# A change to a kernel

A Trainium2 kernel in raw Bass. Each change is traced through the code before it is run; then its result is given, and at the end why.

## The kernel

This version passes the check below. Parts that the changes do not touch are left out, as marked.

~~~python
from contextlib import ExitStack
import numpy as np
import concourse.bass as bass
from concourse import mybir
ALU = mybir.AluOpType
ACT = mybir.ActivationFunctionType
F32 = mybir.dt.float32
AX_X = mybir.AxisListType.X
P = 128
EPS = 1e-5
GROUP = 4
ONE = 1
TWO = 2
LAST_STAGE = 7
def wide(ap, axis, n):
    shape = list(ap.shape)
    shape[axis] = n
    return ap.broadcast_to(shape)
class Parts:
    pass
class Chain:
    def __init__(self, eng, sem, before=0, length=None):
        self.eng, self.sem, self.before, self.length, self.n = eng, sem, before, length, 0
    def __call__(self, ins):
        self.n += 1
        ins.then_inc(self.sem, 1)
        self.eng.wait_ge(self.sem, self.before + self.n)
    def close(self):
        assert self.length == self.n, (self.length, self.n)
def decoder(nc, d, out):
    B, T, D = d["x"].shape
    NG = B // GROUP
    GT = GROUP * T
    KD = D // P
    NKV = d["ctx_768"].shape[1]
    DC = d["ctx_768"].shape[2]
    KB = 125
    NJ = NKV // KB
    C1 = DC - P
    XH, XD = 16, D // 16
# ... lines 41 to 43 left out
    AH, AD = 8, 64
    E = 8
    SLOTS = 2 * P
    HALVES = (2 * B * T - E) // P + E
    PAIRED = HALVES // 2
    NT = PAIRED + E // 2
    ctx = ExitStack()
    with ctx:
# ... lines 52 to 54 left out
        def sem(name):
            stage_sems.append(nc.alloc_semaphore(name=name))
            return stage_sems[-1]
        counts = []
        def count(name, start=ONE):
            counts.append((sem(name), start))
# ... lines 61 to 71 left out
        psum = ctx.enter_context(nc.psum_tensor("banks", [P, 8, 512], F32))
        bank = [psum[:, i, :] for i in range(8)]
        x = sb("x_res", [T, B, D])
        mv = sb("x_mean_var", [T, B, 2])
        rstd = sb("x_rstd", [T, B])
        ident = sb("ident", [P, P])
        norm_tmp = sb("norm_tmp", [T, 3, B])
        stat6 = sb("stat6", [T, B, 6])
# ... lines 80 to 90 left out
        xa = []
# ... lines 92 to 100 left out
        xa[0].wo = sb("x0_wo", [P, KD, D])
        xa[0].bv = sb("x0_bv", [P, KD])
        xa[1].gb = sb("x1_gb", [P, 8])
        xa[1].b_wide = sb("x1_b_wide", [P, 4, P])
# ... lines 105 to 117 left out
        w.bq = first_stage("w_bq", [P, 4])
        w.bk = first_stage("w_bk", [P, 4])
        w.bv = first_stage("w_bv", [P, 4])
        w.bo = first_stage("w_bo", [T, D])
# ... lines 122 to 142 stand in the diff
            (w.ln_g[:], rows(d["L0_attn_ln_gamma"], T)),
            (w.ln_b[:], rows(d["L0_attn_ln_beta"], T)),
            (xa[0].wo[:], d["L0_xWo_T"].rearrange("(k p) n -> p k n", p=P)),
            (xa[0].bv[:], d["L0_xattn_bv"].rearrange("(k p) -> p k", p=P)),
            (xa[0].post[:], rows(d["L0_xattn_bo"], T)),
        ]
        later_loads = [
# ... lines 150 to 163 left out
            (w.ln_gb[:, 0:KD], cols(d["L1_attn_ln_g"], KD)),
            (w.ln_gb[:, KD:2 * KD], cols(d["L1_attn_ln_b"], KD)),
# ... lines 166 to 170 left out
            (xa[1].post[:], rows(d["L1_xattn_bv"], T)),
            (xa[1].gb[:, 0:KD], cols(d["L1_xattn_norm_g"], KD)),
            (xa[1].gb[:, KD:2 * KD], cols(d["L1_xattn_norm_b"], KD)),
            (xa[1].gb[:, 4:5], cols(d["L1_xattn_tnorm_g"][0:P], 1)),
            (xa[1].gb[0:C1, 5:6], d["L1_xattn_tnorm_g"][P:DC].rearrange("(p a) -> p a", a=1)),
            (xa[1].gb[:, 6:7], cols(d["L1_xattn_tnorm_b"][0:P], 1)),
            (xa[1].gb[0:C1, 7:8], d["L1_xattn_tnorm_b"][P:DC].rearrange("(p a) -> p a", a=1)),
# ... lines 178 to 208 stand in the diff
                made(pool.memset(ident[:], 0.0))
                made(pool.affine_select(out=ident[:], in_=ident[:], compare_op=ALU.not_equal, fill=1.0,
                                        base=0, pattern=[[-1, P]], channel_multiplier=1))
                for n in range(2):
# ... lines 213 to 237 stand in the diff
                pool.tensor_scalar(w.ln_b_wide[:, k, :], ident[:, 0:T], 0.0,
                                   w.ln_gb[:, KD + k:KD + k + 1], ALU.mult, ALU.add).then_inc(wide_ready, 1)
# ... lines 240 to 243 left out
        def fold_pe(pe, wide_ready, folded_ps):
            pe.wait_ge(later, later_n)
# ... lines 246 to 284 left out
        BY_HEAD = 2 * 2 * KD * 2
        def weight_by_head(act, i):
            n, k, h, query = i // 8, i // 4 % 2, i // 2 % 2, i % 2
            if i == 0:
                act.wait_ge(later, later_n)
                act.activation(xa[0].bq[:], xa[0].bq[:], ACT.Copy, scale=XD ** -0.5)
            src, dst = (xa[n].wq, xa[n].wqh) if query else (xa[n].wk, xa[n].wkh)
            parts = src[:, k, :].rearrange("c (p h d) -> c h d p", h=2, d=XD)
            act.activation(dst[:, k, h, :].rearrange("c (d p) -> c d p", d=XD), parts[:, h], ACT.Copy,
                           scale=XD ** -0.5 if query else 1.0)
# ... lines 295 to 303 left out
        def make_rstd_dve(dve, chain, std_ready, std_asked, stats, rs, tmp, double, six=None, width=D):
            if six is not None:
                mean_var(dve, chain, six, stats, tmp, width)
            chain(dve.tensor_scalar(tmp[:, 0, :], stats[:, :, 1], 1.0 + EPS if double else 1.0,
                                    EPS * EPS if double else EPS, ALU.mult, ALU.add))
            dve.sem_inc(std_asked, 1)
            dve.wait_ge(std_ready, 1)
            chain(dve.reciprocal(tmp[:, 2, :], tmp[:, 1, :]))
            chain(dve.tensor_tensor(tmp[:, 1, :], tmp[:, 2, :], tmp[:, 2, :], ALU.mult))
            chain(dve.tensor_tensor(tmp[:, 1, :], tmp[:, 1, :], tmp[:, 0, :], ALU.mult))
            chain(dve.tensor_scalar(tmp[:, 1, :], tmp[:, 1, :], -0.5, 1.5, ALU.mult, ALU.add))
            chain(dve.tensor_tensor(rs, tmp[:, 2, :], tmp[:, 1, :], ALU.mult))
        def make_rstd_act(act, std_ready, std_asked, tmp):
            act.wait_ge(std_asked, 1)
            act.activation(tmp[:, 1, :], tmp[:, 0, :], ACT.Sqrt).then_inc(std_ready, 1)
# ... lines 319 to 324 left out
        env = Parts()
        env.keep = keep
        env.nc, env.d, env.B, env.T, env.D, env.NG, env.GT, env.KD = (
            nc, d, B, T, D, NG, GT, KD)
        env.NKV, env.DC, env.KB, env.NJ, env.C1, env.XH, env.XD, env.AH = (
            NKV, DC, KB, NJ, C1, XH, XD, AH)
        env.AD, env.E, env.bank, env.x, env.mv, env.rstd, env.ident, env.norm_tmp = (
            AD, E, bank, x, mv, rstd, ident, norm_tmp)
        env.stat6, env.scratch, env.w, env.xa, env.sem, env.count, env.start_counts = (
            stat6, scratch, w, xa, sem, count, start_counts)
        env.psum, env.XU, env.SU, env.HALF = psum, XU, SU, HALF
        env.residual_stats, env.make_rstd_dve, env.make_rstd_act = (
            residual_stats, make_rstd_dve, make_rstd_act)
        env.k_halves = nc.dram_tensor("k_halves", [B, 2, 2, P, NKV + 1], F32, kind="Internal").ap()
        env.v_rows = nc.dram_tensor("v_rows", [B, P, NJ * XH * (XD + 1)], F32, kind="Internal").ap()
        env.q_halves = nc.dram_tensor("q_halves", [2, 2, 2, P, T], F32, kind="Internal").ap()
        env.x_rows = nc.dram_tensor("x_rows", [ONE + B * T, D], F32, kind="Internal").ap()
        env.y_rows = nc.dram_tensor("y_rows", [ONE + 2 * B * T + (NT + PAIRED) * P, D], F32, kind="Internal").ap()
        env.out = out
        env.cstat = cstat
        env.cmv, env.crstd, env.VH = cmv, crstd, XD + 1
# ... lines 346 to 351 stand in the diff
                  gated_attention, lambda e: cross_attention(e, 1), lambda e: experts(e, 1)]
        for stage in stages[:LAST_STAGE]:
            stage(env)
# ... lines 355 to 357 left out
def self_attention(e):
    nc, sem, bank, x, mv, rstd, ident, w = e.nc, e.sem, e.bank, e.x, e.mv, e.rstd, e.ident, e.w
    T, D, B, NG, GT, KD, H, HD = e.T, e.D, e.B, e.NG, e.GT, e.KD, e.AH, e.AD
    UNITS = GROUP * 2
    HU = H // 2
    SCORE = (0, 6)
    TURNED, PV = bank[2], bank[3]
    psum, PAIR = e.psum, 2
    JOB = (bank[4], bank[5])
# ... lines 367 to 369 left out
    OWN = {0: ("v", 2), 1: ("v", 3)}
    NEXT = {0: (("xT", 0),), 1: (("xT", 1),),
# ... lines 372 to 377 stand in the diff
            return st.enter_context(nc.sbuf_tensor(name, shape, F32))
        y_all, y_stat = e.keep.y, e.keep.y_stat
        xn = sb("sa_xn", [T, GROUP, D])
        xnT = sb("sa_xnT", [P, 2, KD, GT])
        qT = sb("sa_qT", [P, 2, 4, GT])
        kT = sb("sa_kT", [P, 2, 4, GT])
# ... lines 384 to 388 left out
        oT = sb("sa_oT", [P, 2, 4, T])
        crows = sb("sa_ctx_rows", [e.KB, CROWS, e.NJ, e.DC])
# ... lines 391 to 396 stand in the diff
        q_ps, k_ps = count("sa_q_ps"), count("sa_k_ps")
        q_ready, k_ready = count("sa_q_ready"), count("sa_k_ready")
# ... lines 399 to 409 left out
        c_loaded, c_read = [flag(f"sa_ctx_loaded{r}") for r in range(CROWS)], count("sa_ctx_read")
# ... lines 411 to 415 left out
        def unit(n):
            return divmod(n, UNITS)
        e.start_counts()
# ... lines 419 to 425 stand in the diff
                        sp.dma_start(crows[at, b % CROWS], rows_of[at]).then_inc(c_loaded[b % CROWS], 16)
            @block.tensor
            def _(pe):
                def job(g, j, n):
                    r = g % 2
                    to = JOB[n % 2]
# ... lines 432 to 438 left out
                    if j in ("q", "k"):
                        wt, done, ready, to = (w.q, q_ps, q_ready, JOB[0]) if j == "q" else \
# ... lines 441 to 443 left out
                        else:
                            pe.wait_ge(ready, ONE + g * 4 + n)
# ... lines 446 to 451 left out
                    if j == "v":
                        if n == 0:
                            pe.wait_ge(q_ready, ONE + g * 4 + 4)
                        elif n == 1:
                            pe.wait_ge(k_ready, ONE + g * 4 + 4)
# ... lines 457 to 464 left out
                def scores(g, u):
                    r = g % 2
                    s, part = divmod(u, 2)
                    if u == 0:
                        pe.wait_ge(q_ready, ONE + g * 4 + 4)
                        pe.wait_ge(k_ready, ONE + g * 4 + 4)
                    pe.wait_ge(shifted, ONE + least(g * UNITS + u - 1))
# ... lines 472 to 480 left out
                def turn_prob(g, u):
                    pe.wait_ge(weighed, ONE + g * UNITS + u + 1)
                    pe.wait_ge(pT_ready, ONE + g * UNITS + u)
# ... lines 484 to 486 left out
                def values(g, u):
                    r = g % 2
                    s, part = divmod(u, 2)
                    if part == 0:
                        pe.wait_ge(v_dve if s % 2 else v_act, ONE + g * 2 + s // 2 + 1)
                    pe.wait_ge(pT_ready, ONE + g * UNITS + u + 1)
                    pe.wait_ge(oT_ready, ONE + g * UNITS + u)
                    for i in range(PAIR):
                        for odd in range(2):
                            last = pe.matmul(PV[odd * HD:(odd + 1) * HD, i * T:(i + 1) * T],
                                             v[:, r, s, 2 * (PAIR * part + i) + odd, :],
                                             probT[:, u % 2, odd * PAIR + i, :], start=True, stop=True)
                    last.then_inc(pv_ps, 1)
                def project(g, s):
                    to = JOB[Y[s]]
                    if s == 3:
                        pe.wait_ge(v_dve, ONE + least(min(g + 1, NG - 1) * 2 + 1))
                    elif g + 1 < NG:
                        pe.wait_ge(k_ready if s == 2 else q_ready, ONE + (g + 1) * 4 + (1, 3, 4)[s])
                    pe.wait_ge(oT_ready, ONE + g * UNITS + 2 * s + 2)
                    pe.wait_ge(y_done, ONE + g * GROUP + s)
                    for k in range(4):
# ... lines 509 to 518 stand in the diff
                    turn_prob(g, u)
                    if n + 2 < NG * UNITS:
                        scores(*unit(n + 2))
# ... lines 522 to 525 left out
                        job(*j)
                    if u % 2 == 0 and n > 0:
                        project(*divmod(n // 2 - 1, GROUP))
# ... lines 529 to 535 stand in the diff
                        act.wait_ge(xT_ps, ONE + g * KD + n + 1)
                        act.wait_ge(v_ps, ONE + least((g - 1) * GROUP))
                        act.activation(xnT[:, r, n, :], JOB[n][:, 0:GT], ACT.Copy).then_inc(xT_ready, 1)
                    if j == "q":
                        act.wait_ge(q_ps, ONE + g * 4 + n + 1)
# ... lines 541 to 546 stand in the diff
                        act.activation(v[:, r, n, :, 0:HD], JOB[0][0:T, :].rearrange("t (h e) -> t h e", e=HD),
                                       ACT.Copy).then_inc(v_act, 1)
                def exp(g, u):
                    act.wait_ge(shifted, ONE + g * UNITS + u + 1)
                    act.activation(prob[:, u % 2], prob[:, u % 2], ACT.Exp, scale=HD ** -0.5).then_inc(exp_done, 1)
                def copy_probT(g, u):
                    act.wait_ge(pT_ps, ONE + g * UNITS + u + 1)
                    act.wait_ge(pv_ps, ONE + least(g * UNITS + u - 1))
                    act.activation(probT[:, u % 2].rearrange("t a b -> t (a b)"), TURNED[0:T, 0:HU * T],
                                   ACT.Copy).then_inc(pT_ready, 1)
                def copy_oT(g, u):
                    s, part = divmod(u, 2)
                    act.wait_ge(pv_ps, ONE + g * UNITS + u + 1)
                    act.wait_ge(y_ps, ONE + least(g * GROUP + s - 1))
# ... lines 561 to 566 stand in the diff
                for n in range(NG * UNITS):
                    g, u = unit(n)
                    if n > 0:
                        copy_oT(*unit(n - 1))
                    copy_probT(g, u)
                    if n + 2 < NG * UNITS:
# ... lines 573 to 585 stand in the diff
                    dve.tensor_scalar(xn[:, s, :], x[:, b, :], mv[:, b, 0:1], rstd[:, b:b + 1],
# ... lines 587 to 593 stand in the diff
                                          ALU.add).then_inc(k_ready, 1)
                    if j == "v" and n % 2 == 1:
                        dve.wait_ge(v_ps, ONE + g * GROUP + n + 1)
                        dve.wait_ge(pv_ps, ONE + least(g * UNITS - UNITS))
                        dve.tensor_copy(v[:, r, n, :, 0:HD], JOB[1][0:T, :].rearrange("t (h e) -> t h e", e=HD))\
                           .then_inc(v_dve, 1)
                def shift(g, u):
                    dve.wait_ge(s_ps, ONE + g * UNITS + u + 1)
# ... lines 602 to 605 left out
                    dve.wait_ge(mx_done, ONE + g * UNITS + u + 1)
                    dve.wait_ge(pT_ps, ONE + least(g * UNITS + u - 1))
                    dve.tensor_tensor(prob[:, u % 2].rearrange("t (o i) k -> t o i k", o=2), sc,
                                      wide(m4.unsqueeze(3), 3, T), ALU.subtract).then_inc(shifted, 1)
                def weigh(g, u):
                    dve.wait_ge(exp_done, ONE + g * UNITS + u + 1)
                    dve.tensor_reduce(total[:, u % 2, 0, :], prob[:, u % 2], AX_X, ALU.add).then_inc(summed, 1)
                    dve.wait_ge(summed, ONE + (g * UNITS + u) * 2 + 1)
                    dve.reciprocal(total[:, u % 2, 1, :], total[:, u % 2, 0, :]).then_inc(summed, 1)
                    dve.wait_ge(summed, ONE + (g * UNITS + u) * 2 + 2)
                    dve.tensor_tensor(prob[:, u % 2], prob[:, u % 2], wide(total[:, u % 2, 1, :].unsqueeze(2), 2, T),
                                      ALU.mult).then_inc(weighed, 1)
                def keep_y(g, s):
                    b = g * GROUP + s
                    dve.wait_ge(y_ps, ONE + b + 1)
                    dve.tensor_tensor(y_all[:, b, :], JOB[Y[s]][0:T, 0:D], w.bo[:], ALU.add).then_inc(y_done, 1)
                    dve.wait_ge(y_done, ONE + b + 1)
                    dve.memset(e.scratch[0:T, s % GROUP:s % GROUP + 1], 0.0)
                    dve.bn_stats(y_stat[:, b, :], y_all[:, b, :])
                def context_stats(g, s):
                    dve.wait_ge(c_loaded[s % CROWS], (g * (GROUP // CROWS) + s // CROWS) * 32 + 32)
                    dve.memset(e.scratch[:, s:s + 1], 0.0)
                    for j in range(e.NJ):
                        last = dve.bn_stats(e.cstat[:, (g * GROUP + s) * e.NJ + j, :], crows[:, s % CROWS, j, :])
# ... lines 630 to 641 stand in the diff
                    if u % 2 == 1 and n > 1:
                        keep_y(*divmod(n // 2 - 1, GROUP))
                    if n + 1 < NG * UNITS:
                        weigh(*unit(n + 1))
                    if n + 2 < NG * UNITS:
# ... lines 647 to 654 left out
def context_writer(e, layer, first, n, tag, sb):
    nc, sem, bank, ident, d = e.nc, e.sem, e.bank, e.ident, e.d
    H, HD, KB, NJ, NKV, DC, C1, VH = e.XH, e.XD, e.KB, e.NJ, e.NKV, e.DC, e.C1, e.VH
    D = e.D
# ... lines 659 to 662 left out
    TURNED = 4 if layer == 0 else 2
# ... lines 664 to 671 left out
    preset = sem(tag + "preset")
    ctx_loaded = [sem(f"{tag}ctx_loaded{r}") for r in range(LOADS)]
    k_stored, v_stored = [sem(tag + "k_even"), sem(tag + "k_odd")], [sem(tag + "v_even"), sem(tag + "v_odd")]
    cn_ready, cT_ps, cT_ready = e.count(tag + "cn_ready"), e.count(tag + "cT_ps"), e.count(tag + "cT_ready")
    k_ps, k_high, k_low = e.count(tag + "k_ps"), e.count(tag + "k_high"), e.count(tag + "k_low")
# ... lines 677 to 730 left out
    def project(pe, i):
# ... lines 732 to 735 left out
        for m in range(2):
# ... lines 737 to 740 left out
            last.then_inc(k_ps, 1)
        for js, to, done, ready in ((range(2), V01[i % 2], v01_ps, v01_ready),
                                    (range(2, NJ), V2[i % 2], v2_ps, v2_ready)):
            pe.wait_ge(ready, ONE + least(i - 1))
# ... lines 745 to 761 left out
    def copy_cT(act, i):
        for k in range(2):
            act.wait_ge(cT_ps, ONE + 2 * i + k + 1)
            act.wait_ge(v2_ps, ONE + least(i - 1))
            act.activation(ctxT[:, i % TURNED, k, :], TURN[k][:, 0:NKV], ACT.Copy).then_inc(cT_ready, 1)
    def scalar(act, i):
# ... lines 768 to 774 left out
        for m in range(2):
            act.wait_ge(k_ps, ONE + 2 * i + m + 1)
            if i >= 2:
                act.wait_ge(k_stored[i % 2], 16 * (i // 2))
            act.activation(halves[:, i % 2, m, 0, 0:NKV], KEYS[m][:, 0:NKV], ACT.Identity,
                           bias=a.bk[:, m:m + 1]).then_inc(k_high, 1)
# ... lines 781 to 823 left out
def project_context(e):
    nc, sem, bank = e.nc, e.sem, e.bank
    B = e.B
    with ExitStack() as st:
# ... lines 828 to 831 left out
        fold_chain, c_chain, c_asked, c_std = sem("p0_fold"), sem("p0_c_chain"), sem("p0_c_asked"), sem("p0_c_std")
        wide_ready, folded_ps = sem("p0_wide_ready"), sem("p0_folded_ps")
        y_asked, y_std, y_chain = sem("p0_y_asked"), sem("p0_y_std"), sem("p0_y_chain")
        factors_ready, moved, rested = sem("p0_factors_ready"), sem("p0_moved"), sem("p0_rested")
        y_all, y_mv, y_rstd, y_tmp, y_stat, coef = (
            e.keep.y, e.keep.y_mv, e.keep.y_rstd, e.keep.y_tmp, e.keep.y_stat, e.keep.coef)
        x, mv, rstd, w, NG = e.x, e.mv, e.rstd, e.w, e.NG
# ... lines 839 to 841 left out
        with nc.Block() as block:
            @block.sync
            def _(sp):
                c.sync(sp)
                c.stored(sp)
            @block.gpsimd
            def _(pool):
                e.fold_wide(pool, wide_ready)
            @block.tensor
            def _(pe):
                for i in range(B):
                    c.tensor(pe, i)
                    if i == FOLD:
                        e.fold_pe(pe, wide_ready, folded_ps)
            @block.scalar
            def _(act):
                def move(b):
                    act.activation(y_all[:, b, :], y_all[:, b, :], ACT.Identity, bias=coef[:, 2, b:b + 1],
                                   scale=y_rstd[:, b:b + 1]).then_inc(moved, 1)
                    act.activation(x[:, b, :], x[:, b, :], ACT.Identity, bias=coef[:, 1, b:b + 1],
                                   scale=coef[:, 0, b:b + 1]).then_inc(moved, 1)
                for i in range(B):
                    c.scalar(act, i)
                    if i == 0:
                        e.make_rstd_act(act, y_std, y_asked, y_tmp)
                    if i == MOVE:
                        act.wait_ge(factors_ready, 1)
                    if MOVE <= i < MOVE + B // 2:
                        move(2 * (i - MOVE))
                        move(2 * (i - MOVE) + 1)
                    if i == ASK:
                        e.make_rstd_act(act, c_std, c_asked, ctmp)
            @block.vector
            def _(dve):
                def factors():
                    chain = Chain(dve, y_chain)
# ... lines 878 to 896 left out
                for i in range(B):
# ... lines 898 to 903 left out
                    if i == ASK:
                        chain = Chain(dve, c_chain)
# ... lines 906 to 908 left out
def cross_attention(e, layer):
    nc, sem, psum, bank, x, mv, rstd, ident, d = e.nc, e.sem, e.psum, e.bank, e.x, e.mv, e.rstd, e.ident, e.d
    T, D, B, NG, KD, H, HD = e.T, e.D, e.B, e.NG, e.KD, e.XH, e.XD
    KB, NJ, NKV = e.KB, e.NJ, e.NKV
# ... lines 913 to 916 left out
    PV, JOB = bank[6], bank[7]
# ... lines 918 to 928 left out
    with ExitStack() as st:
# ... lines 930 to 933 left out
        def flag(name):
            return sem(n_ + name)
# ... lines 936 to 951 left out
        std_asked, std_ready, pre = flag("std_asked"), flag("std_ready"), flag("pre")
# ... lines 953 to 971 left out
        with nc.Block() as block:
# ... lines 973 to 1151 left out
            def _(act):
# ... lines 1153 to 1170 left out
                def copy_o4(g, u):
# ... lines 1172 to 1174 left out
                    act.activation(o4T[:, s % 2, q, :], PV[:, 0:T], ACT.Copy).then_inc(o4_ready, 1)
# ... lines 1176 to 1203 left out
            def _(pool):
                def make_diag(g, u):
                    pool.wait_ge(max_done, ONE + g * (2 * NU) + 2 * (u + 1))
                    pool.wait_ge(st_ps, ONE + since(g, NU * NJ, NJ * (u - RING + 1)))
                    pool.tensor_tensor(diag[:, u % RING], wide(ident[0:T, 0:T].unsqueeze(1), 1, HU),
                                      wide(mx[:, u % RING, :].unsqueeze(2), 2, T), ALU.mult).then_inc(diag_ready, 1)
                def add_post(g, s):
                    b = g * GROUP + s
                    pool.wait_ge(xn_ready, ONE + b + 1)
                    pool.tensor_tensor(x[:, b, :], x[:, b, :], a.post[:], ALU.add).then_inc(x_post, 1)
# ... lines 1214 to 1226 left out
            def _(dve):
                dve.memset(v[:, :, VROW:], 0.0).then_inc(made, 1)
                chain = Chain(dve, pre)
# ... lines 1230 to 1303 left out
def experts(e, layer):
    nc, sem, bank, x, mv, rstd, ident, d = e.nc, e.sem, e.bank, e.x, e.mv, e.rstd, e.ident, e.d
    T, D, B, NG, GT, KD, E = e.T, e.D, e.B, e.NG, e.GT, e.KD, e.E
# ... lines 1307 to 1313 left out
    NT, PAIRED = e.NT, e.PAIRED
# ... lines 1315 to 1318 left out
    PARTS = 4
    with ExitStack() as st:
# ... lines 1321 to 1324 left out
        def flag(name):
            return sem(n_ + name)
# ... lines 1327 to 1330 left out
        gate_loads, std_asked, std_ready, pre = flag("gate_loads"), flag("std_asked"), flag("std_ready"), flag("pre")
# ... lines 1332 to 1336 left out
        listed, x_loaded = flag("listed"), [flag("x_even"), flag("x_odd")]
# ... lines 1338 to 1360 left out
        with ExitStack() as inner:
# ... lines 1362 to 1388 left out
            per = 2 * B // PARTS
# ... lines 1390 to 1395 left out
            with nc.Block() as block:
                @block.sync
                def _(sp):
                    gate = d["L0_ffn_gate_w"] if layer == 0 else d["router_T"]
                    with nc.allow_non_contiguous_dma(reason="eight columns of the gate"):
                        sp.dma_start(gw[:], gate.rearrange("(k p) n -> p k n", p=P)).then_inc(gate_loads, 16)
                    if with_bias:
                        sp.dma_start(gb[:], d["L0_ffn_gate_b"].partition_broadcast(T)).then_inc(gate_loads, 16)
                    sp.wait_ge(const_made, 7)
                    sp.dma_start(e.x_rows[0:ONE], zero[:]).then_inc(rows_out, 16)
                    for g in range(NG):
                        sp.wait_ge(xn_ready, ONE + g * GROUP + GROUP)
                        sp.dma_start(e.x_rows[ONE + g * GT:ONE + (g + 1) * GT].rearrange("(s t) c -> t s c", t=T),
                                     xn[:, g * GROUP:(g + 1) * GROUP, :]).then_inc(rows_out, 16)
                    sp.wait_ge(owned, 1)
                    load_weights(sp, 0, 0)
                    sp.wait_ge(rows_out, 16 * (NG + 1))
                @block.gpsimd
                def _(pool):
                    made = Chain(pool, const_made)
                    made(pool.iota(iota_i[:], pattern=[[1, NI]], base=0, channel_multiplier=0))
                    made(pool.memset(ones[:], 1.0))
                    made(pool.memset(before[:], 1.0))
                    made(pool.affine_select(out=before[:], in_=before[:], compare_op=ALU.is_gt, fill=0.0,
                                            base=0, pattern=[[1, T]], channel_multiplier=-1))
                    made(pool.iota(row_i[:], pattern=[[B * T, 2], [T, B]], base=ONE, channel_multiplier=1))
                    made(pool.iota(spare_i[:], pattern=[[P, NQ]], base=ONE + 2 * B * T, channel_multiplier=1))
                    made(pool.memset(zero[:], 0.0))
                    pool.wait_ge(listed, 1)
                    pool.wait_ge(rows_out, 16 * (NG + 1))
                    for n in range(2):
                        for j in range(NS):
                            gather(pool, n, j)
                @block.tensor
                def _(pe):
# ... lines 1431 to 1461 left out
                    for n in range(2 * B):
                        part, m = divmod(n, per)
# ... lines 1464 to 1470 left out
                def _(act):
                    e.make_rstd_act(act, std_ready, std_asked, e.norm_tmp)
                    for g in range(NG):
                        for k in range(KD):
                            act.wait_ge(xT_ps, ONE + g * KD + k + 1)
                            if g >= 2:
                                act.wait_ge(logit_ps, ONE + g - 1)
                            act.activation(xTg[:, g % 2, k, :], bank[g % 2 * KD + k][:, 0:GT], ACT.Copy)\
                               .then_inc(xT_ready, 1)
                    act.wait_ge(exp_asked, 1)
                    act.activation(top[:, 2, :], top[:, 2, :], ACT.Exp).then_inc(exp_done, 1)
                @block.vector
                def _(dve):
                    chain = Chain(dve, pre)
# ... lines 1485 to 1638 left out
        with nc.Block() as block:
# ... lines 1640 to 1665 left out
            def _(sp):
                def weights(n, i, r):
                    sp.wait_ge(y_ready, TWO + n - 1)
                    load_weights(sp, n, r)
                def tile(n, i, r):
                    if after(n, i, r):
                        weights(*after(n, i, r))
                all_tiles(sp, tile)
# ... lines 1674 to 1707 left out
            def _(act):
# ... lines 1709 to 1714 left out
                def tile(n, i, r):
                    width = halves(n) * P
                    for f in range(NF):
                        act.wait_ge(up_ps, ONE + n * NF + f + 1)
                        act.wait_ge(down_ps, ONE + n)
                        if layer == 0:
                            act.activation(hT[:, f, 0:width], bank[1 + f % 3][:, 0:width], ACT.Gelu,
                                           bias=b1[:, r, f:f + 1]).then_inc(h_raw, 1)
# ... lines 1723 to 1729 left out
            def _(dve):
                def tile(n, i, r):
                    width = halves(n) * P
                    if layer == 1:
                        for f in range(NF):
                            dve.wait_ge(h_raw, ONE + n * NF + f + 1)
                            dve.tensor_tensor(hT[:, f, 0:width], hT[:, f, 0:width], hT[:, f, 0:width], ALU.mult)\
                               .then_inc(h_ready, 1)
                    dve.wait_ge(down_ps, ONE + n + 1)
                    dve.wait_ge(y_free, TWO + n - 1)
                    for j in range(halves(n)):
                        ps = bank[4 + 2 * r + j][:, 0:D]
                        if layer == 0:
                            last = dve.tensor_tensor(y[:, r, j, :], ps, b2[:, r, :], ALU.add)
                        else:
                            last = dve.tensor_copy(y[:, r, j, :], ps)
                    last.then_inc(y_ready, 1)
                all_tiles(dve, tile)
# ... lines 1748 to 1755 left out
        with nc.Block() as block:
            if layer == 0:
                @block.sync
                def _(sp):
                    late.sync(sp)
                    late.stored(sp)
                @block.tensor
                def _(pe):
                    for m in range(B):
                        late.tensor(pe, m)
                @block.scalar
                def _(act):
                    for m in range(B):
                        late.scalar(act, m)
            else:
                @block.sync
                def _(sp):
                    for g in range(NG):
                        sp.wait_ge(added, 2 * GROUP * (g + 1))
                        sp.dma_start(e.out[g * GROUP:(g + 1) * GROUP].rearrange("b t d -> t b d"),
                                     x[:, g * GROUP:(g + 1) * GROUP, :]).then_inc(out_stored, 16)
                    sp.wait_ge(out_stored, 16 * NG)
            @block.gpsimd
            def _(pool):
                if layer == 0:
                    late.first_loaded(pool)
                for g in range(NG):
                    if g >= RING:
                        pool.wait_ge(added, 2 * GROUP * (g - RING + 1))
                    for c in range(2):
                        first = ONE + c * (B * T) + g * GT
                        pool.dma_start(near[:, g % RING, c], e.y_rows[first:first + GT].rearrange(
                            "(s t) d -> t s d", t=T)).then_inc(collected[g % RING], 16)
            @block.vector
            def _(dve):
                link = Chain(dve, added)
                if layer == 0:
                    late.presets(dve)
                for b in range(B):
                    if layer == 0:
                        late.vector(dve, b)
                    g, s = divmod(b, GROUP)
                    dve.wait_ge(collected[g % RING], 32 * (g // RING + 1))
                    for c in range(2):
                        link(dve.scalar_tensor_tensor(out=x[:, b, :], in0=near[:, g % RING, c, s, :],
                                                      scalar=share[:, c, b:b + 1], in1=x[:, b, :], op0=ALU.mult,
                                                      op1=ALU.add))
                    if layer == 0:
                        e.residual_stats(dve, b)
def gated_attention(e):
    nc, sem, bank, x, mv, rstd, ident, w = e.nc, e.sem, e.bank, e.x, e.mv, e.rstd, e.ident, e.w
    T, D, B, NG, GT, KD = e.T, e.D, e.B, e.NG, e.GT, e.KD
    EE = 512
    NE = EE // P
    with ExitStack() as st:
# ... lines 1811 to 1814 left out
        def flag(name):
            return sem("ga_" + name)
# ... lines 1817 to 1822 left out
        qT, kT = sb("qT", [P, GT]), sb("kT", [P, GT])
# ... lines 1824 to 1826 left out
        asked1, std1, asked2, std2, pre = flag("asked1"), flag("std1"), flag("asked2"), flag("std2"), flag("pre")
# ... lines 1828 to 1838 left out
        with nc.Block() as block:
# ... lines 1840 to 1927 left out
            def _(act):
# ... lines 1929 to 1943 left out
                def silu_u(g, s):
                    act.wait_ge(u_ps, ONE + g * NE + s + 1)
                    act.wait_ge(h_ready, ONE + g * NE)
                    act.activation(uT[:, s, :], bank[6 + s % 2][:, 0:GT], ACT.Silu,
                                   bias=w.b_in_u[:, s:s + 1]).then_inc(u_ready, 1)
# ... lines 1949 to 1972 left out
            def _(pool):
                for g in range(NG):
                    pool.wait_ge(xn1_ready, ONE + g * GROUP + GROUP)
                    pool.tensor_tensor(xn1[:], xn1[:], wide(w.b_out[:].unsqueeze(1), 1, GROUP), ALU.add)\
                        .then_inc(xn1_based, 1)
# ... lines 1978 to 2069 left out
~~~

## The check

Each version is built for the chip and then run in the instruction-level simulator with its race detector on. The run must end, and the outputs must be finite and agree with the reference within bounds. A version can fail by a data race, a semaphore race, a deadlock, NaN or inf, wrong values, a read of memory that it has not written, or a refusal by the build. The simulator fills memory that was never written with NaN and refuses most reads of bytes that still belong to an earlier tile.

## Change 1, to the kernel above

~~~diff
--- before.py
+++ after.py
@@ -122,21 +122,23 @@
         w.ln_g = first_stage("w_ln_g", [T, D])
         w.ln_b = first_stage("w_ln_b", [T, D])
         XP = 4
-        x_loaded = [sem(f"x_loaded{i}") for i in range(XP)]
-        loads = sem("setup_loads")
+        x_loaded = [nc.alloc_semaphore(name=f"x_loaded{i}") for i in range(XP)]
+        qk_loaded = nc.alloc_semaphore(name="w_q_k_loaded")
+        wv_loaded = nc.alloc_semaphore(name="w_v_loaded")
+        loads = nc.alloc_semaphore(name="setup_loads")
         later = nc.alloc_semaphore(name="later_loads")
         const_ready = sem("const_ready")
-        fold_ps = sem("fold_ps")
         def cols(ap, k):
             return ap if k > 1 else ap.rearrange("(p k) -> p k", k=1)
         def rows(ap, parts):
             return ap.partition_broadcast(parts)
+        qk_loads = [
+            (w.q[:], d["L0_Wq"].rearrange("(k p) n -> p k n", p=P)),
+            (w.bq[:], cols(d["L0_bq"], 4)),
+            (w.k[:], d["L0_Wk"].rearrange("(k p) n -> p k n", p=P)),
+            (w.bk[:], cols(d["L0_bk"], 4)),
+        ]
         setup_loads = [
-            (w.q[:], d["L0_Wq"].rearrange("(k p) n -> p k n", p=P)),
-            (w.k[:], d["L0_Wk"].rearrange("(k p) n -> p k n", p=P)),
-            (w.bq[:], cols(d["L0_bq"], 4)),
-            (w.bk[:], cols(d["L0_bk"], 4)),
-            (w.v[:], d["L0_attn_W_v"].rearrange("(k p) n -> p k n", p=P)),
             (w.o[:], d["L0_attn_W_out"].rearrange("(k p) n -> p k n", p=P)),
             (w.bv[:], cols(d["L0_attn_b_v"], 4)),
             (w.bo[:], rows(d["L0_attn_b_out"], T)),
@@ -178,31 +180,40 @@
         ]
         head_biases = [(a, d[f"L{n}_xattn_b{q}"]) for n in range(2) for q, a in (("q", xa[n].bq), ("k", xa[n].bk))]
         turned_bias = nc.dram_tensor("biases_by_head", [len(head_biases), KD * P], F32, kind="Internal").ap()
-        bias_turned = sem("bias_turned")
+        bias_turned = nc.alloc_semaphore(name="bias_turned")
         later_n = 16 * (len(later_loads) + len(head_biases))
+        LATER = 3
         def residual_stats(dve, b, col=None):
             if col is not None:
                 dve.memset(scratch[0:T, col:col + 1], 0.0)
             dve.bn_stats(stat6[:, b, :], x[:, b, :])
+        def load_x(sp, i):
+            per = B // XP
+            sp.dma_start(x[:, i * per:(i + 1) * per, :],
+                         d["x"][i * per:(i + 1) * per].rearrange("b t d -> t b d")).then_inc(x_loaded[i], 16)
+        def load_setup(sp):
+            for dst, src in setup_loads:
+                sp.dma_start(dst, src, allow_slow_non_contiguous=True).then_inc(loads, 16)
+        def turn_biases(sp):
+            for i, (_, src) in enumerate(head_biases):
+                for h in range(2):
+                    sp.dma_start(turned_bias[i].rearrange("(d k p h) -> h d k p", d=XD, k=KD, h=2)[h],
+                                 src.rearrange("(p h d) k -> h d k p", h=2, d=XD)[h],
+                                 allow_slow_non_contiguous=True).then_inc(bias_turned, 16)
+        def load_turned(sp):
+            sp.wait_ge(bias_turned, 32 * len(head_biases))
+            for i, (dst, _) in enumerate(head_biases):
+                sp.dma_start(dst[:], turned_bias[i].rearrange("(q h) -> q h", h=2)).then_inc(later, 16)
+        def load_later(sp, part):
+            for dst, src in later_loads[part * LATER:(part + 1) * LATER]:
+                sp.dma_start(dst, src, allow_slow_non_contiguous=True).then_inc(later, 16)
         with nc.Block() as block:
             @block.sync
             def _(sp):
-                per = B // XP
-                for i in range(XP):
-                    sp.dma_start(x[:, i * per:(i + 1) * per, :],
-                                 d["x"][i * per:(i + 1) * per].rearrange("b t d -> t b d")).then_inc(x_loaded[i], 16)
-                for dst, src in setup_loads:
-                    sp.dma_start(dst, src, allow_slow_non_contiguous=True).then_inc(loads, 16)
-                for i, (_, src) in enumerate(head_biases):
-                    for h in range(2):
-                        sp.dma_start(turned_bias[i].rearrange("(d k p h) -> h d k p", d=XD, k=KD, h=2)[h],
-                                     src.rearrange("(p h d) k -> h d k p", h=2, d=XD)[h],
-                                     allow_slow_non_contiguous=True).then_inc(bias_turned, 16)
-                for dst, src in later_loads:
-                    sp.dma_start(dst, src, allow_slow_non_contiguous=True).then_inc(later, 16)
-                sp.wait_ge(bias_turned, 32 * len(head_biases))
-                for i, (dst, _) in enumerate(head_biases):
-                    sp.dma_start(dst[:], turned_bias[i].rearrange("(q h) -> q h", h=2)).then_inc(later, 16)
+                load_x(sp, 0)
+                for dst, src in qk_loads:
+                    sp.dma_start(dst, src, allow_slow_non_contiguous=True).then_inc(qk_loaded, 16)
+                sp.dma_start(w.v[:], d["L0_attn_W_v"].rearrange("(k p) n -> p k n", p=P)).then_inc(wv_loaded, 16)
             @block.gpsimd
             def _(pool):
                 made = Chain(pool, const_ready)
@@ -213,25 +224,19 @@
                     wt = xa[n]
                     made(pool.memset(wt.wk[C1:P, 1, :], 0.0))
                     made(pool.memset(wt.wv[C1:P, 1, :], 0.0))
-            @block.vector
-            def _(dve):
-                for b in range(B):
-                    if b % (B // XP) == 0:
-                        dve.wait_ge(x_loaded[b // (B // XP)], 16)
-                    residual_stats(dve, b)
-                dve.wait_ge(fold_ps, 1)
-                dve.tensor_tensor(w.bo[:], w.bo[:], bank[0][0:T, 0:D], ALU.add)
-                dve.tensor_tensor(xa[0].post[:], xa[0].post[:], bank[3][0:T, 0:D], ALU.add)
-            @block.tensor
-            def _(pe):
-                pe.wait_ge(loads, 16 * len(setup_loads))
-                for k in range(4):
-                    pe.matmul(bank[0][0:T, 0:D], wide(w.bv[:, k:k + 1], 1, T), w.o[:, k, :],
-                              start=(k == 0), stop=(k == 3))
-                for k in range(KD):
-                    last = pe.matmul(bank[3][0:T, 0:D], wide(xa[0].bv[:, k:k + 1], 1, T), xa[0].wo[:, k, :],
-                                     start=(k == 0), stop=(k == KD - 1))
-                last.then_inc(fold_ps, 1)
+        def attention_biases_pe(pe, banks, fold_ps):
+            pe.wait_ge(loads, 16 * len(setup_loads))
+            for k in range(4):
+                pe.matmul(banks[0][0:T, 0:D], wide(w.bv[:, k:k + 1], 1, T), w.o[:, k, :],
+                          start=(k == 0), stop=(k == 3))
+            for k in range(KD):
+                last = pe.matmul(banks[1][0:T, 0:D], wide(xa[0].bv[:, k:k + 1], 1, T), xa[0].wo[:, k, :],
+                                 start=(k == 0), stop=(k == KD - 1))
+            last.then_inc(fold_ps, 1)
+        def attention_biases_dve(dve, banks, fold_ps, folded):
+            dve.wait_ge(fold_ps, 1)
+            dve.tensor_tensor(w.bo[:], w.bo[:], banks[0][0:T, 0:D], ALU.add).then_inc(folded, 1)
+            dve.tensor_tensor(xa[0].post[:], xa[0].post[:], banks[1][0:T, 0:D], ALU.add).then_inc(folded, 1)
         def fold_wide(pool, wide_ready):
             pool.wait_ge(later, later_n)
             for k in range(KD):
@@ -346,6 +351,11 @@
         env.fold_wide, env.fold_pe, env.fold_dve, env.FOLDS = fold_wide, fold_pe, fold_dve, FOLDS
         env.weight_by_head, env.BY_HEAD = weight_by_head, BY_HEAD
         env.later, env.later_n = later, later_n
+        env.load_x, env.load_setup, env.load_later = load_x, load_setup, load_later
+        env.turn_biases, env.load_turned, env.XP = turn_biases, load_turned, XP
+        env.LATERS = -(-len(later_loads) // LATER)
+        env.x_loaded, env.qk_loaded, env.qk_n, env.wv_loaded = x_loaded, qk_loaded, 16 * len(qk_loads), wv_loaded
+        env.attention_biases_pe, env.attention_biases_dve = attention_biases_pe, attention_biases_dve
         env.SLOTS, env.NT, env.PAIRED = SLOTS, NT, PAIRED
         end_stage()
         stages = [self_attention, project_context, lambda e: cross_attention(e, 0), lambda e: experts(e, 0),
@@ -372,6 +382,8 @@
             2: (("q", 0), ("k", 0)), 3: (("q", 1), ("k", 1)), 4: (("q", 2), ("k", 2)), 5: (("q", 3), ("k", 3)),
             6: (("v", 0),), 7: (("v", 1),)}
     CROWS = 2
+    X0 = B // e.XP
+    BY_HEAD_AT = 5 * UNITS
     R16 = e.KB // 16 * 16
     with ExitStack() as st:
         def sb(name, shape):
@@ -391,6 +403,8 @@
         count, flag = e.count, sem
         std_asked, std_ready = flag("sa_std_asked"), flag("sa_std_ready")
         pre = flag("sa_pre")
+        rest_asked, rest_std, rest_pre = flag("sa_rest_asked"), flag("sa_rest_std"), flag("sa_rest_pre")
+        fold_ps, folded = flag("sa_fold_ps"), flag("sa_folded")
         xn_ready = count("sa_xn_ready")
         xT_ps = count("sa_xT_ps")
         xT_ready = count("sa_xT_ready")
@@ -419,7 +433,17 @@
         with nc.Block() as block:
             @block.sync
             def _(sp):
+                for i in range(1, e.XP):
+                    e.load_x(sp, i)
+                    if i == 1:
+                        e.load_setup(sp)
                 for b in range(B):
+                    if CROWS <= b < CROWS + e.LATERS:
+                        e.load_later(sp, b - CROWS)
+                    if b == CROWS + e.LATERS:
+                        e.turn_biases(sp)
+                    if b == CROWS + e.LATERS + 2:
+                        e.load_turned(sp)
                     sp.wait_ge(c_read, ONE + least(b - CROWS + 1))
                     rows_of = e.d["ctx_768"][b].rearrange("(j p) c -> p j c", p=e.KB)
                     for at in (slice(0, R16), slice(R16, e.KB)):
@@ -509,10 +533,15 @@
                         last = pe.matmul(to[0:T, 0:D], oT[:, s % 2, k, :], w.o[:, k, :],
                                          start=(k == 0), stop=(k == 3))
                     last.then_inc(y_ps, 1)
+                pe.wait_ge(e.qk_loaded, e.qk_n)
                 for j in FIRST:
+                    if j == ("v", 0):
+                        pe.wait_ge(e.wv_loaded, 16)
                     job(0, *j)
                 scores(0, 0)
                 scores(0, 1)
+                e.attention_biases_pe(pe, (TURNED, PV), fold_ps)
+                pe.wait_ge(folded, 2)
                 for n in range(NG * UNITS):
                     g, u = unit(n)
                     jobs = jobs_of(g, u)
@@ -529,7 +558,8 @@
                 project(NG - 1, GROUP - 1)
             @block.scalar
             def _(act):
-                e.make_rstd_act(act, std_ready, std_asked, e.norm_tmp)
+                e.make_rstd_act(act, std_ready, std_asked, e.norm_tmp[:, :, 0:X0])
+                act.wait_ge(e.qk_loaded, e.qk_n)
                 def job(g, j, n):
                     r = g % 2
                     if j == "xT":
@@ -541,6 +571,10 @@
                         act.wait_ge(s_ps, ONE + least(g * UNITS - UNITS))
                         act.activation(qT[:, r, n, :], JOB[0][:, 0:GT], ACT.Identity,
                                        bias=w.bq[:, n:n + 1]).then_inc(q_ready, 1)
+                    if j == "k" and g == 0:
+                        act.wait_ge(k_ps, ONE + n + 1)
+                        act.activation(kT[:, 0, n, :], JOB[1][:, 0:GT], ACT.Identity,
+                                       bias=w.bk[:, n:n + 1]).then_inc(k_ready, 1)
                     if j == "v" and n % 2 == 0:
                         act.wait_ge(v_ps, ONE + g * GROUP + n + 1)
                         act.wait_ge(pv_ps, ONE + least(g * UNITS - UNITS))
@@ -561,6 +595,8 @@
                     act.activation(oT[:, s % 2, PAIR * part:PAIR * (part + 1), :].rearrange("p a b -> p (a b)"),
                                    PV[:, 0:PAIR * T], ACT.Copy).then_inc(oT_ready, 1)
                 for j in FIRST:
+                    if j == ("v", 0):
+                        e.make_rstd_act(act, rest_std, rest_asked, e.norm_tmp[:, :, X0:B])
                     job(0, *j)
                 exp(0, 0)
                 exp(0, 1)
@@ -573,13 +609,20 @@
                         exp(*unit(n + 2))
                     for j in jobs_of(g, u):
                         job(*j)
-                    if UNITS <= n < UNITS + e.BY_HEAD:
-                        e.weight_by_head(act, n - UNITS)
+                    if BY_HEAD_AT <= n < BY_HEAD_AT + e.BY_HEAD:
+                        e.weight_by_head(act, n - BY_HEAD_AT)
                 copy_oT(NG - 1, UNITS - 1)
             @block.vector
             def _(dve):
-                chain = Chain(dve, pre)
-                e.make_rstd_dve(dve, chain, std_ready, std_asked, mv, rstd[:], e.norm_tmp, False, e.stat6)
+                def stats(part):
+                    dve.wait_ge(e.x_loaded[part], 16)
+                    for b in range(part * X0, (part + 1) * X0):
+                        e.residual_stats(dve, b)
+                def row_factors(chain, ready, asked, first, end):
+                    e.make_rstd_dve(dve, chain, ready, asked, mv[:, first:end], rstd[:, first:end],
+                                    e.norm_tmp[:, :, first:end], False, e.stat6[:, first:end])
+                stats(0)
+                row_factors(Chain(dve, pre), std_ready, std_asked, 0, X0)
                 def norm(g, s):
                     dve.wait_ge(xT_ps, ONE + g * KD)
                     b = g * GROUP + s
@@ -587,7 +630,7 @@
                                       ALU.subtract, ALU.mult).then_inc(xn_ready, 1)
                 def job(g, j, n):
                     r = g % 2
-                    if j == "k":
+                    if j == "k" and g > 0:
                         dve.wait_ge(k_ps, ONE + g * 4 + n + 1)
                         dve.wait_ge(s_ps, ONE + least(g * UNITS - UNITS))
                         dve.tensor_scalar(kT[:, r, n, :], JOB[1][:, 0:GT], w.bk[:, n:n + 1], None,
@@ -630,12 +673,16 @@
                     last.then_inc(c_read, 1)
                 for s in range(GROUP):
                     norm(0, s)
+                for part in range(1, e.XP):
+                    stats(part)
+                row_factors(Chain(dve, rest_pre), rest_std, rest_asked, X0, B)
                 for j in FIRST:
                     job(0, *j)
                 for s in range(GROUP):
                     norm(1, s)
                 shift(0, 0)
                 shift(0, 1)
+                e.attention_biases_dve(dve, (TURNED, PV), fold_ps, folded)
                 weigh(0, 0)
                 for n in range(NG * UNITS):
                     g, u = unit(n)
~~~

### Trace

1. Hunks in order.
- Setup semaphores: `x_loaded`, `loads`, `bias_turned` come from `nc.alloc_semaphore`; `qk_loaded` and `wv_loaded` are new; setup `fold_ps` goes. `qk_loads` has four transfers; `w.v` is separate.
- Setup block: SP keeps x part 0, q/k and v loads. The rest becomes helpers. The DVE and PE blocks go, replaced by `attention_biases_pe/dve` on two passed banks.
- `env` gains the helpers, `XP`, `LATERS` and the semaphores.
- self_attention constants: `X0 = B // e.XP`, `BY_HEAD_AT = 5 * UNITS`. New flags: `rest_*`, `fold_ps`, `folded`.
- SP: x parts 1 to 3, setup loads, then later loads between context rows.
- PE: waits on `qk_loaded`, `wv_loaded` and `folded`; bias fold in banks 2 and 3.
- ACT: split Sqrt, k copies for group 0, head reordering at unit 40.
- DVE: `stats(part)` and `row_factors` for columns 0:X0, then X0:B; k only for g > 0; bias fold after two shifts.

2. Weights and x. `w.q`, `w.bq`, `w.k`, `w.bk` give 4 * 16 = 64, and `qk_n` is `16 * len(qk_loads)` = 64. Only the full sum is waited on, so the completion order of the four does not matter. PE and ACT both wait for it. DVE reads `w.bk` from g = 1 after `k_ps`, which PE increments after its own wait. `w.v` is covered by `pe.wait_ge(e.wv_loaded, 16)`. Each x part has its own semaphore, waited to 16 before that part's `bn_stats`. Closed.

3. Bias fold. Does it collide in banks 2 and 3? `TURNED` and `PV` are first used by `turn_prob` and `values`, which stand after `pe.wait_ge(folded, 2)`. The jobs use banks 4 and 5. The exact score banks are set in omitted lines, starting from `SCORE = (0, 6)`. PE waits for all of `loads`, then increments `fold_ps`; DVE waits for 1 and adds. Two increments of `folded` release PE. DVE gets there after `shift(0, 1)`, whose scores PE issued before the fold. No cycle. `w.bo` is later read in `keep_y` after `y_ps`, which PE issues after the `folded` wait, so that read is ordered.

4. Is `k_ready` met by increments of two engines? It starts at ONE. ACT adds four for g = 0. DVE's first one for g = 1 follows `k_ps` at ONE + 5, and PE, before its job for (k, 0) of g = 1, waits `ONE + 4` on `k_ready` in `scores(0, 0)`. ACT's four therefore precede DVE's first. A middle group, g = 2, writes `kT[:, 0]` after `s_ps` reaches ONE + 8, by which time PE has read the slot. The last group is DVE only. Closed.

5. Could ACT and DVE deadlock over the rest factors? ACT reaches `rest_asked` before ("v", 0). The q and k work ahead of it needs PE and ACT only, since DVE has already issued `norm(0, s)`. DVE asks after parts 1 to 3 arrive; SP issues those without any wait. DVE joins the v jobs after `rest_std`. The omitted `FIRST` list could alter this, but the printed lines show no cycle. With separate semaphores, `rest_std` is not met by the first Sqrt.

6. Later loads. They start at b = 2, three per context row; the turned biases follow two rows after `turn_biases`. SP waits at these rows only on `c_read`, and `load_turned` waits for the full 32 * 4 = 128. `weight_by_head` is moved to unit 40. The later-load count is partly hidden, so the exact row is not formed; nothing printed makes the needed context row depend on ACT unit 40. The 16 trips end at unit 55, which requires enough groups; B is not printed.

7. First trip of the DVE statistics. Part 0 runs
`dve.bn_stats(stat6[:, b, :], x[:, b, :])`
for b = 0 to X0 - 1. None of these carries `then_inc`. The next DVE work is
`row_factors(Chain(dve, pre), std_ready, std_asked, 0, X0)`.
With `six` given, `make_rstd_dve` calls `mean_var(dve, chain, six, stats, tmp, width)` before anything else. Is there a wait between the `bn_stats` writes and the reads of `e.stat6[:, 0:X0]`? `Chain.__call__` takes an instruction, increments, and waits after it. So the chain's first wait follows the first chained instruction and covers that one only. With `before=0` and n = 0, nothing waits on the `bn_stats`.

8. Does something older order them? Before the change the `bn_stats` stood in the setup block and `mean_var` in the next stage's block, with `end_stage()` and the block's end between. The change removes that boundary. The wait `dve.wait_ge(e.x_loaded[part], 16)` precedes the writes and says nothing of their completion. `std_asked` and `std_ready` come after `mean_var`.

9. Does the DVE queue itself order it? The Trainium skill's VectorE page states that the DRAIN does not make a same-engine read after write safe, and that a consumer directly after its producer can read stale values without a semaphore. Its in-order issue is therefore no proof of completion. The neighbours follow that rule: `weigh` waits on `summed` between reduce and reciprocal, and `keep_y` waits `y_done` before `bn_stats` of its own output. The body of `mean_var` is left out; its role is to turn `six` into mean and variance, and no semaphore of the `bn_stats` exists for it to wait on.

10. Second place: parts 1 to 3 write `stat6[:, X0:B]`, again with no increment, and `row_factors(Chain(dve, rest_pre), ...)` follows directly. Its last write, column B - 1, is again adjacent to the first reader. By contrast `norm(1, s)` reads `rstd` columns of the first part, whose final write is chained and waited. The two parts use disjoint columns of `norm_tmp`.

11. Weighing. Loads, fold banks, `k_ready` and the cross-engine waits hold on the printed lines. The fault met first is the unordered write and read of `stat6` on DVE, on every schedule, near the start of self attention; the same fault recurs for the rest. Since the race detector is on, the forecast is a data race. The remaining doubt is the omitted body of `mean_var` and whether the detector counts this same-engine pair.

Verdict before the run: it fails with a data race (chance of passing: 27 in 100).

### Result

The version failed with a data race.

~~~text
RaceCondition: Single-core race (core 0)
READ(stat6) without proper synchronization with prior op WRITE(stat6) which is DVE instruction #1, but this READ is only synchronized with DVE instructions through #0.
Prior Instruction I-2810 : DVE BNStats wait:S[x_loaded0]>=16 out=[dt.float32@stat6_set:[[192, 112], [1, 6]]] in=[dt.float32@x_res_set:[[8192, 112], [1, 256]]] 
Current Instruction I-2818 : DVE TensorTensor out=[dt.float32@norm_tmp_set:[[96, 112], [1, 8]]] in=[dt.float32@stat6_set+1:[[192, 112], [6, 8]], dt.float32@stat6_set+4:[[192, 112], [6, 8]]] op=AluOpType.add  update:S[sa_pre]++1
~~~

## Trying a fix

Step 7 found this fault: the prior `BNStats`, DVE instruction #1, wrote `stat6` without an increment, and I-2818, the first `sa_pre` instruction, read it, synchronized only through #0. Step 10 names the rest. Each final `bn_stats` must be completed and waited for before `mean_var`.

~~~diff
--- before.py
+++ after.py
@@ -187,5 +187,5 @@
             if col is not None:
                 dve.memset(scratch[0:T, col:col + 1], 0.0)
-            dve.bn_stats(stat6[:, b, :], x[:, b, :])
+            return dve.bn_stats(stat6[:, b, :], x[:, b, :])
         def load_x(sp, i):
             per = B // XP
@@ -618,10 +618,12 @@
                     dve.wait_ge(e.x_loaded[part], 16)
                     for b in range(part * X0, (part + 1) * X0):
-                        e.residual_stats(dve, b)
+                        last = e.residual_stats(dve, b)
+                    return last
                 def row_factors(chain, ready, asked, first, end):
                     e.make_rstd_dve(dve, chain, ready, asked, mv[:, first:end], rstd[:, first:end],
                                     e.norm_tmp[:, :, first:end], False, e.stat6[:, first:end])
-                stats(0)
-                row_factors(Chain(dve, pre), std_ready, std_asked, 0, X0)
+                chain = Chain(dve, pre)
+                chain(stats(0))
+                row_factors(chain, std_ready, std_asked, 0, X0)
                 def norm(g, s):
                     dve.wait_ge(xT_ps, ONE + g * KD)
@@ -675,6 +677,8 @@
                     norm(0, s)
                 for part in range(1, e.XP):
-                    stats(part)
-                row_factors(Chain(dve, rest_pre), rest_std, rest_asked, X0, B)
+                    last = stats(part)
+                chain = Chain(dve, rest_pre)
+                chain(last)
+                row_factors(chain, rest_std, rest_asked, X0, B)
                 for j in FIRST:
                     job(0, *j)
~~~

Each chain now starts with the last `bn_stats` of its columns and waits for 1 before `mean_var`; DVE is FIFO, so the earlier ones are covered too. The same Chain object goes on counting, so later waits shift by one together, and no semaphore is added. The risk is a left-out use of `sa_pre` totals, or a second fault in the moved loads, the fold or the two-engine `k_ready` that the early stop hid. Chance of passing: 77 in 100.

The patched version passed the check.

The run confirms that chaining the final `bn_stats` of each column range satisfies the check; the patched version was not run on a chip. It cures the fault: one wait per range covers every write of that range, and no semaphore is added. It gives up only the unwaited passage from the last `bn_stats` to `mean_var`, which was the fault itself. The two chained waits were not tested apart, and no other printed place needs mending.

## Why change 1 failed

The rule, that the order of the VectorE queue alone does not make a same-engine read after write safe, comes from the message and the VectorE page of the Trainium skill. Before the change the end of the setup block stood between the statistics and their reader. The skill's PSUM page calls the VectorE queue strict FIFO, so an increment on the last write covers the earlier ones.

On a chip. The b = 7 write directly precedes the reader. The VectorE page measured stale reads for adjacent pairs, though not for `bn_stats`, and found that one intervening op removes them. Harm is therefore likely from b = 7 rather than from the b = 0 write that the check named; this was not run.

The trace in hindsight. The forecast was right. Steps 7 and 8 decided it. One clause of step 7 is too narrow: the wait after the first chained instruction does not cover "that one only", since on the FIFO queue it covers the `bn_stats` before it too. It comes too late for the first chained instruction, which is the reader in the message. Step 7 rested on the left-out body of `mean_var`; the message settles that it reads `stat6` in a TensorTensor chained on `sa_pre`, and that the detector counts a same-engine pair. Step 6 left B open. The message gives 8192 elements per row of x and 256 per b, so B is 32, there are 64 units, and the reordering at units 40 to 55 fits. Step 10's second place was not reached by the failing run; the patched version closes it with `chain(last)` after part 3. Steps 2 to 6 found no fault, and the patched version passes with those lines unchanged.

To carry over. When work moves out of an earlier block to stand before its reader on the same VectorE queue, check that the reader waits for an increment that covers the last write, on that write or on a later compute instruction of the queue, or that an explicit drain stands between them, because the block end that ordered them is gone.
